# A change to a kernel

A Trainium2 kernel in raw Bass. Each change is traced through the code before it is run; then its result is given, and at the end why.

## The inputs

From the reference program:

~~~python
kernel_name = 'mk_hybrid_d1_jaxref_r8_f18a81'
~~~

The reference program's inputs, by name, type and shape:

~~~text
L0_attn_a_hidden_states: float32 [1, 2048, 256]
L0_attn_a_Wq_idx: float32 [256, 256]
L0_attn_a_bq_idx: float32 [256]
L0_attn_a_Wk_idx: float32 [256, 256]
L0_attn_a_bk_idx: float32 [256]
L0_attn_a_idx_w: float32 [4]
L0_attn_a_w_ctrl: float32 [256]
L0_attn_a_b_ctrl: float32 []
L0_attn_a_Wq: float32 [256, 3072]
L0_attn_a_W_dkv: float32 [256, 128]
L0_attn_a_kv_norm_w: float32 [64]
L0_attn_a_W_ukv: float32 [64, 4096]
L0_attn_a_Wo: float32 [2048, 256]
L0_attn_b_w_dkv: float32 [128, 256]
L0_attn_b_w_q: float32 [256, 256]
L0_attn_b_w_uk: float32 [256, 128]
L0_attn_b_w_uv: float32 [256, 128]
L0_attn_b_w_o: float32 [256, 256]
L0_ffn_gate_w: float32 [256, 8]
L0_ffn_w1: float32 [8, 256, 224]
L0_ffn_w2: float32 [8, 224, 256]
L0_ffn_w3: float32 [8, 256, 224]
L0_ffn_sw1: float32 [256, 224]
L0_ffn_sw2: float32 [224, 256]
L0_ffn_sw3: float32 [256, 224]
L0_ffn_expert_bias: float32 [8]
~~~

## The kernel

This version passes the check below. Parts that the changes do not touch are left out, as marked.

~~~python
from contextlib import ExitStack
import concourse.bass as bass
from concourse import mybir
F32 = mybir.dt.float32
F32R = mybir.dt.float32r
BF16 = mybir.dt.bfloat16
U32 = mybir.dt.uint32
I32 = mybir.dt.int32
ALU = mybir.AluOpType
ACT = mybir.ActivationFunctionType
AX = mybir.AxisListType
P = 128
S = 2048
D = 256
NT = S // P
KC = D // P
CH = 512
NCH = S // CH
LN_EPS = 1e-5
NEG = -1.0e9
HA, DN, DR, DV, RANK = 16, 128, 64, 128, 64
HALF = DR // 2
# ... lines 23 to 29 stand in the diff
SLOPE = 0.0625
KVB = 128
SCALE_B = float(DHB) ** -0.5
R_LO, R_HI2, R_ALIBI, R_MAX = 16, 32, 48, 49
HIDE = -1.0e30
# ... lines 35 to 50 left out
class Chain:
    def __init__(self, eng, sem):
        self.eng, self.sem, self.n = eng, sem, 0
    def step(self, ins):
        ins.then_inc(self.sem, 1)
        self.n += 1
    def wait(self, back=0):
        self.eng.wait_ge(self.sem, self.n - back if back else self.n)
class Phase(ExitStack):
# ... lines 60 to 62 left out
    def sb(self, name, shape, dt=F32):
        return self.enter_context(self.nc.sbuf_tensor(f"{self.tag}_{name}", shape, dt))
    def sem(self, name):
        self.used.append(self.enter_context(self.nc.semaphore(f"{self.tag}_{name}")))
# ... lines 67 to 75 left out
def layernorm(nc, tag, x, xT, bank, ident, mean, rstd, keep=None, gate_w=None, gate_in=None, logits=None, load=None):
    DEEP = 4
    with Phase(nc, tag) as phase:
        sb, sem = phase.sb, phase.sem
# ... lines 80 to 83 left out
        xn = [sb(f"xn{p}", [P, D]) for p in range(DEEP)] if keep is None else []
# ... lines 85 to 95 left out
        def normal(t):
            return xn[t % DEEP][:] if keep is None else keep[:, t, :]
        with nc.Block() as block:
# ... lines 99 to 103 left out
            def _(dve):
# ... lines 105 to 124 left out
                for t in range(NT):
                    if keep is None and t >= DEEP:
# ... lines 127 to 179 left out
def index_mask(nc, arg, x, xT, psum, bank, const, bias, bias_at, q_rows):
    with Phase(nc, "ix") as phase:
        sb, sem = phase.sb, phase.sem
# ... lines 183 to 195 left out
        with Phase(nc, "ixp") as inner:
# ... lines 197 to 215 left out
            with nc.Block() as block:
# ... lines 217 to 232 left out
                def _(pe):
                    pe.wait_ge(loaded, LOADS * 16)
                    for n in range(HI * NCH):
                        h, c = divmod(n, NCH)
# ... lines 237 to 248 left out
                def _(act):
                    act.wait_ge(loaded, LOADS * 16)
                    for n in range(HI * NCH):
                        h, c = divmod(n, NCH)
# ... lines 253 to 258 left out
                def _(dve):
                    chain = Chain(dve, dve_step)
                    dve.wait_ge(loaded, LOADS * 16)
                    for k in range(KC):
                        chain.step(nc.vector.tensor_copy(ctrl_wide[:, k, :], ctrl[:, k:k + 1].to_broadcast([P, P])))
                    chain.wait()
                    nc.vector.tensor_reduce(pooled[:], xT[:], AX.X, ALU.add).then_inc(pooled_ready, 1)
                    for n in range(HI * NCH):
                        h, c = divmod(n, NCH)
# ... lines 268 to 314 left out
def index_scores(nc, tag, g, xT, psum, w_q, b_q, q_stack, k_stack, k_lo, q_alone, relu, weight, scores, high, low):
# ... lines 316 to 319 left out
    def pair(h):
        return psum[:, h * WIDE:(h + 1) * WIDE]
    with Phase(nc, tag) as phase:
# ... lines 323 to 331 left out
        with nc.Block() as block:
# ... lines 333 to 350 left out
            def _(pe):
                for n in range(HI * QC):
                    c, h = divmod(n, HI)
                    for k in range(KC):
                        last = nc.tensor.matmul(pair(h)[:, c * CH:(c + 1) * CH], w_q[:, k, h, :, :].rearrange("p a d -> p (a d)"),
# ... lines 356 to 359 left out
                for u in range(UNITS):
                    t, half = divmod(u, HALVES)
                    if half == 0:
                        pe.wait_ge(staged, 2 * (t + 1))
                    for h in range(HI):
# ... lines 365 to 368 left out
                        for part, (queries, keys) in enumerate(((q_stack[:, h, t * P:(t + 1) * P], k_stack[:, h, :]),
                                                                (q_alone[t % 2][:, h, :], k_lo[:, h // 2, :]))):
                            for c in range(2):
                                cols = slice(half * WIDE + c * CH, half * WIDE + (c + 1) * CH)
                                last = nc.tensor.matmul(pair(h)[:, c * CH:(c + 1) * CH], queries, keys[:, cols],
# ... lines 374 to 376 left out
            def _(act):
                for n in range(HI * QC):
                    c, h = divmod(n, HI)
                    act.wait_ge(projected, n + 1)
                    nc.scalar.activation(q_stack[:, h, c * CH:(c + 1) * CH], pair(h)[:, c * CH:(c + 1) * CH], ACT.Identity,
                                         bias=b_q[:, h:h + 1]).then_inc(high_done, 1)
                for u in range(UNITS):
                    for h in range(HI):
# ... lines 385 to 387 left out
                        nc.scalar.activation(relu[:, h, :], pair(h), ACT.Relu).then_inc(relu_done, 1)
            @block.vector
            def _(dve):
                for n in range(HI * QC):
                    c, h = divmod(n, HI)
                    rows, cols = low(h), slice(c * CH, (c + 1) * CH)
                    dve.wait_ge(high_done, n + 1)
                    nc.vector.scalar_tensor_tensor(out=q_stack[rows, h, cols], in0=pair(h)[rows, c * CH:(c + 1) * CH],
                                                   scalar=b_q[rows, h:h + 1], in1=q_stack[rows, h, cols].bitcast(F32),
                                                   op0=ALU.add, op1=ALU.subtract).then_inc(low_done, 1)
                for u in range(UNITS):
                    t, half = divmod(u, HALVES)
# ... lines 400 to 408 left out
def index_threshold(nc, tag, g, arg, xT, bank, const, scores, kth, masked, junk_act, row, flag, aim, shift, places, best,
# ... lines 410 to 431 left out
    with Phase(nc, tag) as phase:
# ... lines 433 to 457 left out
        with nc.Block() as block:
            @block.sync
            def _(sp):
# ... lines 461 to 467 left out
                for n, name in enumerate(("cos_q", "sin_q", "neg_sin_q")):
                    sp.dma_start(rope[:, n], arg[name]).then_inc(rope_in, 16)
                for n in range(2 * PAIRS):
                    t, i = divmod(n, 2)
# ... lines 472 to 476 left out
            def _(pool):
                pool.wait_ge(rope_in, 3 * 16)
                for n in range(PAIRS):
                    cos = rope[:, 0, n, :].unsqueeze(1).unsqueeze(1).to_broadcast([P, HEADS, 2, HALF])
                    sin, neg_sin = (rope[:, m, n, :].unsqueeze(1).to_broadcast([P, HEADS, HALF]) for m in (1, 2))
# ... lines 482 to 561 left out
            def _(pe):
                pe.wait_ge(absorb_in, 2 * 16)
                for n in range(HG * KC):
                    h, c = divmod(n, KC)
# ... lines 566 to 592 left out
            def _(dve):
# ... lines 594 to 602 left out
                    one.step(tensor(at["step"], at["high"], at["low"], ALU.subtract))
# ... lines 604 to 611 left out
                    step(tensor(at["step"], at["at_lo"], at["at_hi"], ALU.subtract))
# ... lines 613 to 623 left out
                    step(tensor(at["step"], at["hi"], at["lo"], ALU.subtract))
                    wait()
                    step(tensor(at["step"], at["step"], at["part"], ALU.mult))
# ... lines 627 to 697 left out
                before = chain.n
                with dve.Fori(0, PROBES - 1) as r:
                    chain.n = r * PROBE_STEPS + before
                    count(r)
                    probe(first=False)
                chain.n = before + (PROBES - 1) * PROBE_STEPS
# ... lines 704 to 717 left out
                step(tensor(pick[:], places[:].unsqueeze(1).to_broadcast(wide), row["rank"][:].unsqueeze(2).to_broadcast(wide),
# ... lines 719 to 767 left out
def prepare_a(nc, arg, x, xT, bank, const, k_hi, k_lo, c_stack, w_out, nowhere):
    with Phase(nc, "pa") as phase:
        sb, sem = phase.sb, phase.sem
# ... lines 771 to 801 left out
        with nc.Block() as block:
# ... lines 803 to 847 left out
            def _(act):
# ... lines 849 to 866 left out
                nc.scalar.activation(nowhere[:], bank[5][:, 0:D], ACT.Copy)
            @block.vector
            def _(dve):
# ... lines 870 to 888 left out
                chain.step(nc.vector.tensor_tensor(sq[:], raw[:, :, 0:RANK],
                                                   rms[:].unsqueeze(2).to_broadcast([P, NT, RANK]), ALU.mult))
                chain.wait()
                nc.vector.tensor_tensor(keys[:, :, 0:RANK], sq[:],
                                        norm_w[:].unsqueeze(1).to_broadcast([P, NT, RANK]), ALU.mult).then_inc(keys_ready, 1)
# ... lines 894 to 901 left out
def attention_a(nc, arg, x, xT, bank, const, k_hi, k_lo, c_stack, bias, w_out, nowhere, q_rows):
    NG = HA // GH
    chunks = [(t + 4) // 4 for t in range(NT)]
    QB = [GH * sum(chunks[:t]) for t in range(NT + 1)]
    TB = [t * (t + 1) // 2 for t in range(NT + 1)]
    QN, TN = QB[NT], TB[NT]
    RING = 4
    DEEP = 4
    SUMS = 4
    with Phase(nc, "aa") as phase:
        sb, sem = phase.sb, phase.sem
# ... lines 913 to 918 left out
        pt_lo = [sb(f"pt_lo{n}", [P, GH * P], F32R) for n in range(RING)]
        out_t = sb("out_t", [P, GH * P])
        y_out = [sb(f"y_out{p}", [P, 2 * D]) for p in range(GH // 2)]
        chunk_max = [sb(f"chunk_max{p}", [P, GH, NCH]) for p in range(2)]
# ... lines 923 to 930 stand in the diff
        q_in = [sem(f"q_in{p}") for p in range(DEEP)]
        q_hi_done = sem("q_hi_done")
        q_lo_done = sem("q_lo_done")
        scores_ready = sem("scores_ready")
# ... lines 935 to 944 left out
        inv_done = sem("inv_done")
# ... lines 946 to 948 left out
        spread_done = sem("spread_done")
        x_added = sem("x_added")
        emptied = sem("emptied")
        no_key_set = sem("no_key_set")
# ... lines 953 to 986 stand in the diff
                def load(i, t):
                    g = i * NT + t
                    sp.wait_ge(q_lo_done, g + 1)
                    at = slice(g, g + 1) if isinstance(g, int) else bass.ds(g, 1)
                    sp.dma_start(q_row[t % DEEP][:], q_rows[at].rearrange("a p n -> p (a n)")).then_inc(q_in[t % DEEP], 16)
                with sp.Fori(0, NG) as i:
# ... lines 993 to 995 left out
            def _(pool):
                def split_queries(i, t):
                    pool.wait_ge(q_hi_done, i * NT + t + 1)
                    nc.gpsimd.tensor_tensor(q_lo[t % 2][:], q_row[t % DEEP][:], q_hi[t % 2][:].bitcast(F32),
                                            ALU.subtract).then_inc(q_lo_done, 1)
                def clear_empty(i, t):
# ... lines 1002 to 1021 stand in the diff
                        nc.gpsimd.tensor_tensor(x[:, t, :], spread[:], x[:, t, :], ALU.add).then_inc(nowhere_added, 1)
                        pool.wait_ge(nowhere_added, t + 1)
                    pool.wait_ge(y_taken, (g + SUMS) * (GH // 2) + pair + 1)
                    for h in range(2 * pair, 2 * pair + 2):
                        pool.wait_ge(x_added, g * GH + h + 4 * GH)
                        nc.gpsimd.tensor_tensor(x[:, t, :], y_out[pair][:, h % 2 * D:(h % 2 + 1) * D], x[:, t, :],
                                                ALU.add).then_inc(x_added, 1)
                def before():
                    pool.sem_inc(q_lo_done, DEEP)
                    pool.sem_inc(x_added, 4 * GH)
                    pool.sem_inc(inv_done, SUMS)
                    for t in range(2):
# ... lines 1034 to 1050 stand in the diff
                    g, n = i * NT + t, i * QN + QB[t] + h * chunks[t] + c
                    w = min(CH, (t + 1) * P - c * CH)
                    if h == 0 and c == 0:
                        pe.wait_ge(q_lo_done, g + 1 + DEEP)
                    pe.wait_ge(scores_out, n + 1)
                    out = score_bank[(QB[t] + h * chunks[t] + c) % 2]
                    cols, head = slice(c * CH, c * CH + w), slice(h * P, (h + 1) * P)
                    nc.tensor.matmul(out[:, 0:w], q_hi[t % 2][:, head], k_hi[:, cols], start=True, stop=False)
                    nc.tensor.matmul(out[:, 0:w], q_hi[t % 2][:, head], k_lo[:, cols], start=False, stop=False)
                    nc.tensor.matmul(out[:, 0:w], q_lo[t % 2][:, head], k_hi[:, cols], start=False,
                                     stop=True).then_inc(scores_ready, 1)
                def turn(i, t, j):
                    g, n = i * NT + t, i * TN + TB[t] + j
                    if j == 0:
                        pe.wait_ge(exp_done, g * GH + GH)
                    pe.wait_ge(pt_lo_done, n + 1)
                    for h in range(GH):
                        last = nc.tensor.transpose(turn_bank[(TB[t] + j) % RING][:, h * P:(h + 1) * P],
                                                   prob[t % 2][h][:, j * P:(j + 1) * P], const["ident"][:])
                    last.then_inc(turned, 1)
                def weigh(i, t, j):
                    g, n = i * NT + t, i * TN + TB[t] + j
                    out, ring = out_bank, (TB[t] + j) % RING
                    pe.wait_ge(pt_lo_done, n + 1 + RING)
                    if j == 0:
                        pe.wait_ge(kept, g + 1)
                    nc.tensor.matmul(out[:], c_stack[:, j, :], pt_hi[ring][:], start=j == 0, stop=j == t,
                                     skip_group_check=True)
                    nc.tensor.matmul(out[0:RANK, :], c_stack[:, j, 0:RANK], pt_lo[ring][:], start=False, stop=j == t,
                                     skip_group_check=True).then_inc(pv_done, 1)
                def leave(i, t, pair):
                    g = i * NT + t
                    pe.wait_ge(kept, g + 1 + 1)
                    pe.wait_ge(y_taken, (g + SUMS) * (GH // 2) + pair)
                    for h in range(2 * pair, 2 * pair + 2):
                        head = i * GH + h
                        last = nc.tensor.matmul(y_bank[:, h % 2 * D:(h % 2 + 1) * D], out_t[:, h * P:(h + 1) * P],
                                                w_out[:, head if isinstance(head, int) else bass.ds(head, 1), :],
                                                start=True, stop=True)
                    last.then_inc(y_ready, 1)
                def before():
                    pe.sem_inc(turned, TN)
                    pe.sem_inc(pv_done, RING)
                    pe.sem_inc(y_ready, GH // 2)
# ... lines 1095 to 1114 stand in the diff
                    act.wait_ge(q_in[t % DEEP], (i * (NT // DEEP) + t // DEEP + 1) * 16)
                    act.wait_ge(scores_ready, i * QN + (QB[t - 1] if t else QB[NT - 1] - QN) + QN)
                    nc.scalar.activation(q_hi[t % 2][:], q_row[t % DEEP][:], ACT.Copy).then_inc(q_hi_done, 1)
                def exponentials(i, t, h):
                    g, L = i * NT + t, (t + 1) * P
                    act.wait_ge(max_ready, g * GH + h + 1)
                    if h == 0:
                        act.wait_ge(total_turned, g + 1)
                    nc.scalar.activation(prob[t % 2][h][:, 0:L], prob[t % 2][h][:, 0:L], ACT.Exp,
                                         bias=neg_max[t % SUMS][:, h:h + 1],
                                         accum_out=total[t % SUMS][:, h:h + 1]).then_inc(exp_done, 1)
                def split_turned(i, t, j):
                    n = i * TN + TB[t] + j
                    act.wait_ge(turned, n + 1 + TN)
                    act.wait_ge(pv_done, n + 1)
                    nc.scalar.activation(pt_hi[(TB[t] + j) % RING][:], turn_bank[(TB[t] + j) % RING], ACT.Copy).then_inc(pt_hi_done, 1)
                def keep(i, t):
                    g = i * NT + t
                    act.wait_ge(pv_done, i * TN + TB[t + 1] + RING)
                    act.wait_ge(y_ready, (g + 1) * (GH // 2))
                    nc.scalar.activation(out_t[:], out_bank, ACT.Copy).then_inc(kept, 1)
                def take_out(i, t, pair):
                    g = i * NT + t
                    act.wait_ge(y_ready, (g + 1) * (GH // 2) + pair + 1)
                    act.wait_ge(x_added, (g - 1) * GH + 2 * pair + 2 + 4 * GH)
                    if pair == 0:
                        act.wait_ge(inv_done, g + 1 + SUMS)
                    for h in range(2 * pair, 2 * pair + 2):
                        half = slice(h % 2 * D, (h % 2 + 1) * D)
                        last = nc.scalar.activation(y_out[pair][:, half], y_bank[:, half], ACT.Copy,
                                                    scale=inv[t % SUMS][:, h:h + 1])
                    last.then_inc(y_taken, 1)
                def before():
                    act.sem_inc(kept, 1)
                    act.sem_inc(y_taken, SUMS * GH // 2)
                    for t in range(2):
# ... lines 1151 to 1171 stand in the diff
                    g, n = i * NT + t, i * QN + QB[t] + h * chunks[t] + c
                    w = min(CH, (t + 1) * P - c * CH)
                    if h == 0 and c == 0:
                        dve.wait_ge(inv_done, g + 1)
                        dve.wait_ge(turned, i * TN + (TB[t - 1] if t else TB[NT - 1] - TN) + TN)
                    dve.wait_ge(scores_ready, n + 1 + QN)
                    dve.sem_inc(take_go, 1)
                    nc.vector.tensor_tensor_reduce(prob[t % 2][h][:, c * CH:c * CH + w],
                                                   score_bank[(QB[t] + h * chunks[t] + c) % 2][:, 0:w],
                                                   bias[:, TRI[t] + c * CH:TRI[t] + c * CH + w], 1.0, -BIG, ALU.add, ALU.max,
                                                   chunk_max[t % 2][:, h, c:c + 1]).then_inc(scores_out, 1)
                    if c == chunks[t] - 1:
                        dve.wait_ge(scores_out, n + 1 + 2)
                        nc.vector.tensor_reduce(neg_max[t % SUMS][:, h:h + 1], chunk_max[t % 2][:, h, 0:c + 1], AX.X, ALU.max,
                                                negate=True).then_inc(max_ready, 1)
                def split_turned(i, t, j):
                    n = i * TN + TB[t] + j
                    ring = (TB[t] + j) % RING
                    dve.wait_ge(pt_hi_done, n + 1)
                    nc.vector.tensor_tensor(pt_lo[ring][:], turn_bank[(TB[t] + j) % RING], pt_hi[ring][:].bitcast(F32),
                                            ALU.subtract).then_inc(pt_lo_done, 1)
                def invert(i, t):
                    g = i * NT + t
                    dve.wait_ge(exp_done, g * GH + GH)
                    dve.wait_ge(y_taken, (g + 1) * (GH // 2))
                    nc.vector.reciprocal(inv[t % SUMS][:], total[t % SUMS][:]).then_inc(total_turned, 1)
                def before():
                    dve.sem_inc(scores_out, 2)
                    dve.sem_inc(pt_lo_done, RING)
# ... lines 1201 to 1214 stand in the diff
        w_dkv = sb("w_dkv", [P, KC, KVB])
        w_q = sb("w_q", [P, KC, D])
        w_uk = sb("w_uk", [P, D])
        w_uv = sb("w_uv", [P, D])
# ... lines 1219 to 1227 left out
        FIRST_Q, FIRST_K, FIRST_V, ALL = NCH, NCH + KC * NCH, NCH + 2 * KC * NCH, NCH + 2 * KC * NCH + NT // 2
        with nc.Block() as block:
# ... lines 1230 to 1245 left out
            def _(pe):
                pe.wait_ge(loaded, 4 * 16)
                for n in range(ALL):
# ... lines 1249 to 1257 left out
                    elif n < FIRST_K:
                        m, c = divmod(n - FIRST_Q, NCH)
# ... lines 1260 to 1262 left out
                    elif n < FIRST_V:
                        m, c = divmod(n - FIRST_K, NCH)
# ... lines 1265 to 1274 left out
            def _(act):
                for n in range(ALL):
# ... lines 1277 to 1280 left out
                    elif n < FIRST_V:
                        m, c = divmod((n - FIRST_Q) % (KC * NCH), NCH)
# ... lines 1283 to 1290 left out
            def _(dve):
                for n in range(FIRST_Q, FIRST_V):
                    m, c = divmod((n - FIRST_Q) % (KC * NCH), NCH)
# ... lines 1294 to 1299 left out
def attention_b(nc, arg, x, xT, psum, bank, const, stash, values):
    GB = 4
    NG = HB // GB
    DEEP, LATE = 4, 5
# ... lines 1304 to 1309 left out
    ALL = NG * NQ
    EVENTS = NG * NCH
    def order():
        steps = []
        def scores(m):
            return [("s", m, h) for h in (1, 0, 3, 2)] if m < ALL else []
        def turns(m):
            return [("turn", m // NQ * NCH + ENDS.index(m % NQ))] if 0 <= m < ALL and m % NQ in ENDS else []
        for m in range(LEAD):
            steps += scores(m) + turns(m - 1)
        for i in range(ALL + 3):
            fresh = scores(i + LEAD)
            for h in range(GB):
                if i < ALL:
                    steps.append(("t", i, h))
                steps += fresh[h:h + 1]
            if 1 <= i <= ALL:
                steps += [("weigh", i - 1, h) for h in range(GB)]
                if (i - 1) % NQ in ENDS:
                    steps.append(("keep", (i - 1) // NQ * NCH + ENDS.index((i - 1) % NQ)))
            steps += turns(i + LEAD - 1)
            if i >= 2 and (i - 2) % NQ in ENDS and (i - 2) // NQ < NG:
                steps.append(("flip", (i - 2) // NQ * NCH + ENDS.index((i - 2) % NQ)))
        return steps
    STEPS = order()
    SLOT = {what: n for n, what in enumerate(w for w in STEPS if w[0] in ("t", "turn", "flip"))}
    PIECE = {what: n for n, what in enumerate(w for w in STEPS if w[0] == "s")}
    SLOTS_USED, PAIRS = len(SLOT), len(PIECE) // 2
    with Phase(nc, "ab") as phase:
        sb, sem = phase.sb, phase.sem
        q_stack = [[sb(f"q_stack{p}{n}", [P, S], F32R) for n in range(2)] for p in range(2)]
        k_stack = [[sb(f"k_stack{p}{n}", [P, S], F32R) for n in range(2)] for p in range(2)]
        after = sb("after", [P, 2, 2, P], BF16)
# ... lines 1343 to 1347 left out
        neg_max = [sb(f"neg_max{p}", [4 * GB, P], F32R) for p in range(2)]
# ... lines 1349 to 1351 left out
        inv = [sb(f"inv{p}", [P, HB, 1]) for p in range(DEEP)]
# ... lines 1353 to 1368 left out
        inv_done = sem("inv_done")
# ... lines 1370 to 1381 left out
        with nc.Block() as block:
            @block.sync
            def _(sp):
# ... lines 1385 to 1400 left out
                for g in range(2, NG):
                    stage(g)
            @block.gpsimd
            def _(pool):
                pool.wait_ge(same_loaded, 16)
                for p in range(2):
                    for n in range(2):
                        for half in range(2):
                            for which, stack in enumerate((q_stack, k_stack)):
# ... lines 1410 to 1412 left out
                for e in range(EVENTS):
                    g, c = divmod(e, NCH)
                    pool.wait_ge(t_taken, SLOT[("turn", e)] + 1)
                    for h in range(GB):
                        at = base(h) + R_MAX
                        nc.gpsimd.dma_start(q_stack[g % 2][h // 2][at:at + 1, c * CH:(c + 1) * CH].bitcast(F32),
                                            neg_max[e % 2][4 * h:4 * h + 4, :].bitcast(F32)).then_inc(max_in[e % 2], 16)
            @block.tensor
            def _(pe):
                def score(m, h):
# ... lines 1423 to 1438 left out
                def turn_max(e):
                    slot = SLOT[("turn", e)]
# ... lines 1441 to 1463 left out
                def weigh(i, h):
                    g, (c, kb) = i // NQ, T_QUADS[i % NQ]
                    e, q0 = g * NCH + c, max(c * CH, kb * P)
                    w = (c + 1) * CH - q0
                    pe.wait_ge(t_taken, SLOT[("t", i, h)] + 1)
                    if kb == 0 and h == 0 and e >= 1:
                        pe.wait_ge(kept, e)
                    at = q0 - c * CH
                    last = nc.tensor.matmul(o_bank[32 * h:32 * h + DHB + 1, at:at + w], values[:, g * GB + h, kb, :],
                                            prob[i % 2][h][:, 0:w], start=kb == 0, stop=kb == 4 * c + 3,
                                            skip_group_check=True)
                    if h == GB - 1:
                        last.then_inc(pv_done, 1)
# ... lines 1477 to 1494 left out
                for what in STEPS:
                    if what[0] == "s":
                        score(*what[1:])
                    elif what[0] == "t":
                        transposed_score(*what[1:])
                    elif what[0] == "turn":
                        turn_max(what[1])
                    elif what[0] == "weigh":
                        weigh(*what[1:])
                    elif what[0] == "flip":
# ... lines 1505 to 1520 left out
            def _(act):
# ... lines 1522 to 1528 left out
                def negate(e):
                    slot = SLOT[("turn", e)]
# ... lines 1531 to 1533 left out
                    nc.scalar.activation(neg_max[e % 2][:], t_bank[slot % RING][0:4 * GB, 0:P], ACT.Copy,
                                         scale=-1.0).then_inc(t_taken, 1)
                def keep(e):
                    g, c = divmod(e, NCH)
                    act.wait_ge(pv_done, g * NQ + ENDS[c] + 1)
                    if e >= 2:
                        act.wait_ge(t_ready, SLOT[("flip", e - 2)] + 1)
                    nc.scalar.activation(o_rows[e % 2][:], o_bank, ACT.Copy).then_inc(kept, 1)
                def store_sums(e):
                    (g, c), slot = divmod(e, NCH), SLOT[("flip", e)]
# ... lines 1544 to 1548 left out
                for what in STEPS:
                    if what[0] == "t":
                        exponential(*what[1:])
                    elif what[0] == "turn":
                        negate(what[1])
                    elif what[0] == "keep":
                        keep(what[1])
                    elif what[0] == "flip":
# ... lines 1557 to 1564 left out
            def _(dve):
# ... lines 1566 to 1569 left out
                def maxima(m, h):
                    (t, part), piece = S_QUADS[m % NQ], PIECE[("s", m, h)]
                    pair, at = piece // 2, 4 * h + t % 4
# ... lines 1573 to 1575 left out
                    nc.vector.tensor_reduce(part_max[e % 2][:, at:at + 5:4, part], s_pair[pair % 2][:, :, 0:w],
                                            AX.X, ALU.max).then_inc(s_used, 1)
                    if m % NQ in ENDS and h == 2:
                        dve.wait_ge(s_used, pair + 1)
                        if e >= 2:
                            dve.wait_ge(t_ready, SLOT[("turn", e - 2)] + 1)
# ... lines 1582 to 1587 left out
                for t in range(NT + LATE):
                    p = t % DEEP
                    if t < NT:
                        nc.vector.reciprocal(inv[p][:], o_sums[:, t, :, DHB:]).then_inc(inv_done, 1)
# ... lines 1592 to 1595 left out
                    if t < NT:
                        dve.wait_ge(inv_done, t + 1)
                        if t >= DEEP:
                            dve.wait_ge(o_turned, t - DEEP + 1)
                        nc.vector.tensor_tensor(o[p].rearrange("p (h d) -> p h d", d=DHB), o_sums[:, t, :, 0:DHB],
                                                inv[p][:].to_broadcast([P, HB, DHB]), ALU.mult).then_inc(o_done, 1)
def experts(nc, tag, x, xT, xn, bank, const, router, w13, w2, shared_in, routed_in, rows, done, store=None):
    gate_w, prior, before, number, lane, code, trash = (router[name] for name in (
        "gate_w", "prior", "before", "number", "lane", "code", "trash"))
    ALL = NT + SLOTS
    DEEP = 4
# ... lines 1607 to 1609 left out
    with Phase(nc, tag) as phase:
        sb, sem = phase.sb, phase.sem
# ... lines 1612 to 1674 left out
        def routed_walk(eng, step):
            for n in range(8):
                step(NT // 4 + n // 4, n % 4, NT + n)
            with eng.Fori(NT // 4 + 2, ALL // 4) as i:
# ... lines 1679 to 1682 left out
        def there(like, lag, first=0, last=ALL):
            return first <= like - lag < last
        with nc.Block() as block:
# ... lines 1686 to 1723 left out
            def _(pe):
# ... lines 1725 to 1734 left out
                def count():
                    pe.wait_ge(chosen_done, 1)
                    nc.tensor.matmul(within, before[:], chosen[:].rearrange("p t e -> p (t e)"),
# ... lines 1738 to 1740 left out
                def invert(m):
                    pe.wait_ge(tagged_done, 2 * (m + 1))
                    for t in range(NT):
                        last = nc.tensor.matmul(bank[7][:, 0:2 * SLOTS], in_lane[:, m, t, :],
                                                tagged[:, m, t, :, :].rearrange("p a j -> p (a j)"),
                                                start=m == 0 and t == 0, stop=m == TOPK - 1 and t == NT - 1)
                    last.then_inc(inverted, 1)
# ... lines 1748 to 1769 left out
                def turn(n, tile):
                    pe.wait_ge(h_done, tile + 1 + 2)
                    pe.wait_ge(h_t_done, tile + 1)
                    for c in range(2):
                        last = nc.tensor.transpose(turn_bank[n % 2][0:HH, c * P:(c + 1) * P],
                                                   h[n % 2][:, c * HH:(c + 1) * HH], const["ident"][:])
                    last.then_inc(turned, 1)
# ... lines 1777 to 1784 left out
                def step(i, n, like):
                    tile = i * 4 + n
                    if there(like, 0, NT):
                        flip(i, n, tile)
                    if there(like, 1):
                        up(n + 1, tile - 1, like - 1)
                    if there(like, 2):
                        turn(n, tile - 2)
                    if there(like, 3):
                        down(n + 1, tile - 3, like - 3)
# ... lines 1795 to 1802 left out
                for tile in range(NT):
# ... lines 1804 to 1806 left out
                    for m in range(TOPK):
                        if tile == INVERT_AFTER[m]:
                            invert(m)
# ... lines 1810 to 1812 left out
            def _(act):
                act.sem_inc(h_t_done, 2)
                def step(i, n, like):
                    tile = i * 4 + n
                    if there(like, 0, NT):
# ... lines 1818 to 1821 left out
                    if there(like, 1):
# ... lines 1823 to 1826 left out
                        elif isinstance(i, int):
# ... lines 1828 to 1832 left out
                    if there(like, 2):
# ... lines 1834 to 1844 left out
            def _(dve):
# ... lines 1846 to 1849 left out
                def tile_step(i, n, like):
                    tile = i * 4 + n
                    if there(like, 1):
# ... lines 1853 to 1862 left out
                    if there(like, 3):
                        take(i + (n - 3) // 4, (n - 3) % 4, tile - 3, like - 3 < NT)
                def take(i, n, tile, shared):
                    y = y_bank[n % 2][:, 0:D]
                    dve.wait_ge(down_done, tile + 1 + 2)
                    if shared:
                        nc.vector.tensor_tensor(x[:, tile, :], x[:, tile, :], y, ALU.add).then_inc(y_taken, 1)
                    else:
                        if not isinstance(i, int) or i > NT // 4:
                            dve.wait_ge(stored[n], (i - NT // 4) * 16)
                        nc.vector.tensor_copy(rows_out[n][:], y).then_inc(y_taken, 1)
# ... lines 1874 to 1884 left out
                def spread(m):
                    flat = [P, NT, SLOTS]
                    step(tensor(in_tile[:, m], number[:].unsqueeze(1).to_broadcast(flat),
                                tile_of[:, m, :].unsqueeze(2).to_broadcast(flat), ALU.is_equal))
                    wait()
                    step(tensor(tagged[:, m, :, 0, :], in_tile[:, m], code[:, m, :].unsqueeze(2).to_broadcast(flat), ALU.mult))
                    tensor(tagged[:, m, :, 1, :], in_tile[:, m], gate[:, m, :].unsqueeze(2).to_broadcast(flat),
                           ALU.mult).then_inc(tagged_done, 1)
                def lanes(m):
                    flat = [P, NT, P]
                    tensor(in_lane[:, m], lane[:].unsqueeze(1).to_broadcast(flat),
                           slot[:, m, :].unsqueeze(2).to_broadcast(flat), ALU.is_equal).then_inc(tagged_done, 1)
# ... lines 1897 to 1900 left out
                tensor(prob[:], logits, top[:].unsqueeze(2).to_broadcast(wide), ALU.subtract).then_inc(shifted, 1)
# ... lines 1902 to 1906 left out
                step(tensor(prob[:], prob[:], top[:].unsqueeze(2).to_broadcast(wide), ALU.mult))
                wait()
                step(tensor(biased[:], prob[:], prior[:].unsqueeze(1).to_broadcast(wide), ALU.add))
                wait()
                shared(0)
                for e in range(E):
                    one = biased[:, :, e:e + 1]
                    n = e + 1
                    step(tensor(better[:, e, :, 0:n], one.to_broadcast([P, NT, n]), biased[:, :, 0:n], ALU.is_gt))
                    if n < E:
                        step(tensor(better[:, e, :, n:E], one.to_broadcast([P, NT, E - n]), biased[:, :, n:E], ALU.is_ge))
# ... lines 1918 to 1944 left out
                end, next_end = ends
                for far in (1, 2, 4):
                    step(tensor(next_end[:, far:], end[:, far:], end[:, :E - far], ALU.add))
                    step(copy(next_end[:, :far], end[:, :far]))
                    wait()
                    end, next_end = next_end, end
                shared(5)
                step(tensor(tiles[:], end[:], tiles[:], ALU.subtract))
# ... lines 1953 to 1957 left out
                step(tensor(place[:], place[:], tiles[:].unsqueeze(1).to_broadcast(wide), ALU.add))
# ... lines 1959 to 1973 left out
                spread(0)
# ... lines 1975 to 1977 left out
                spread(1)
# ... lines 1979 to 1982 left out
                step(tensor(passed[:], number[:].unsqueeze(2).to_broadcast(shape), end[:].unsqueeze(1).to_broadcast(shape), ALU.is_ge))
# ... lines 1984 to 2011 left out
def program(nc, arg, out):
    with ExitStack() as ctx:
        def sb(name, shape, dt=F32, scope=None):
            return (scope or ctx).enter_context(nc.sbuf_tensor(name, shape, dt))
# ... lines 2016 to 2041 left out
        with ExitStack() as a:
# ... lines 2043 to 2050 left out
            nowhere = sb("nowhere", [P, D], F32, a)
            prepare_a(nc, arg, x, xT, bank, const, k_hi, k_lo, c_stack, w_out, nowhere)
            attention_a(nc, arg, x, xT, bank, const, k_hi, k_lo, c_stack, bias, w_out, nowhere, q_rows)
        w13 = sb("w13", [P, KC, EE, 2 * HID])
        w2 = sb("w2", [HH, 2, EE, D])
        def router_tiles(tag, f):
            tile = {name: sb(f"{tag}_{name}", shape, F32, f) for name, shape in (
                ("gate_w", [P, KC, E]), ("prior", [P, E]), ("before", [P, P]), ("number", [P, SLOTS]), ("lane", [P, P]),
                ("code", [P, TOPK, NT]), ("trash", [P, SLOTS]))}
            return tile
        def load_router(sp, router, router_in):
            sp.dma_start(router["gate_w"][:], arg["gate_w"].rearrange("(c p) e -> p c e", p=P)).then_inc(router_in, 16)
            sp.dma_start(router["prior"][:], arg["expert_bias"].partition_broadcast(P)).then_inc(router_in, 16)
            sp.dma_start(router["before"][:], arg["before"]).then_inc(router_in, 16)
# ... lines 2065 to 2141 left out
    after = np.stack([np.where(col > row, HIDE, 0.0), np.where(row > col, HIDE, 0.0)])
# ... lines 2143 to 2157 left out
~~~

## The check

Each version is built for the chip and then run in the instruction-level simulator with its race detector on. The run must end, and the outputs must be finite and agree with the reference within bounds. A version can fail by a data race, a semaphore race, a deadlock, NaN or inf, wrong values, a read of memory that it has not written, or a refusal by the build. The simulator fills memory that was never written with NaN and refuses most reads of bytes that still belong to an earlier tile.

## Change 1, to the kernel above

~~~diff
--- before.py
+++ after.py
@@ -23,7 +23,7 @@
 HI, DI = 4, 64
 RMS_EPS = 1e-6
 GH = 4
-LAG, SPLIT_AT, SCORES_BY, Y_AT = 3, 0.4, 0.75, (0.1, 0.3)
+LAG, SPLIT_AT, SCORES_FROM, SCORES_BY, Y_AT, INVERT_AT = 3, 0.4, 0.5, 2.5, (1.1, 2.1), 0.9
 SCALE_A = 1.0 / float(DN + DR) ** 0.5
 HB = 16
 DHB = D // HB
@@ -923,8 +923,8 @@
         neg_max = [sb(f"neg_max{p}", [P, GH]) for p in range(SUMS)]
         total = [sb(f"total{p}", [P, GH]) for p in range(SUMS)]
         inv = [sb(f"inv{p}", [P, GH]) for p in range(SUMS)]
-        filled = [sb(f"filled{p}", [P, GH]) for p in range(2)]
-        empty = [sb(f"empty{p}", [P, 1]) for p in range(2)]
+        filled = [sb(f"filled{p}", [P, GH]) for p in range(SUMS)]
+        empty = [sb(f"empty{p}", [P, 1]) for p in range(SUMS)]
         no_key = sb("no_key", [P, 1])
         twice = sb("twice", [P, GH])
         spread = sb("spread", [P, D])
@@ -953,34 +953,37 @@
         nowhere_added = sem("nowhere_added")
         score_bank, turn_bank, out_bank = bank[0:2], bank[2:2 + RING], bank[6]
         y_bank = bank[7]
-        def plan(t, left, scored, split):
+        def events(last):
             todo = []
-            for j in range(t + 1):
-                todo.append((j / (t + 1), ("turn", j)))
-                todo.append(((j + LAG) / (t + 1) + 2e-6, ("weigh", j)))
-            if left:
-                todo += [(Y_AT[pair], ("y", pair)) for pair in range(GH // 2)]
-            if scored:
-                n = GH * chunks[(t + 1) % NT]
-                for k in range(n):
-                    todo.append(((k + 0.5) / n * SCORES_BY, ("score", *divmod(k, chunks[(t + 1) % NT]))))
-            if split:
-                todo.append((SPLIT_AT, ("split",)))
+            for t in range(NT):
+                for j in range(t + 1):
+                    todo.append((TB[t] + j, ("turn", t, j)))
+                    todo.append((TB[t] + j + LAG + 2e-6, ("weigh", t, j)))
+                end = TB[t] + t + LAG
+                todo.append((end + 3e-6, ("keep", t)))
+                todo.append((TB[t] + INVERT_AT, ("invert", t)))
+                todo += [(end + Y_AT[pair] if t < NT - 1 else TN + NT, ("y", t, pair)) for pair in range(GH // 2)]
+                if not last or t + 1 < NT:
+                    n = GH * chunks[(t + 1) % NT]
+                    span = max(0.1, t + 1 + SCORES_FROM - SCORES_BY)
+                    for k in range(n):
+                        todo.append((TB[t] - SCORES_FROM + (k + 0.5) / n * span,
+                                     ("score", t + 1, *divmod(k, chunks[(t + 1) % NT]))))
+                if not last or t + 2 < NT:
+                    todo.append((TB[t] + SPLIT_AT * (t + 1), ("split", t + 2)))
             return [what for _, what in sorted(todo, key=lambda one: one[0])]
         def behind(steps, lags):
-            mine = [(n + lags[what[0]], n, what) for n, what in enumerate(steps) if what[0] in lags]
+            begun = {what[1]: n for n, what in enumerate(steps) if what[0] == "turn" and what[2] == 0}
+            mine = [(min(n + lags[what[0]], begun.get(what[1], len(steps)) - 0.5) if what[0] == "score" else n + lags[what[0]],
+                     n, what) for n, what in enumerate(steps) if what[0] in lags]
             return [what for _, _, what in sorted(mine)]
-        def walk(eng, before, step, finish):
-            def passes(i, last):
-                for t in range(NT):
-                    ahead = [(i + (t + n) // NT, (t + n) % NT) for n in (1, 2)]
-                    there = [not last or t + n < NT for n in (1, 2)]
-                    step(i, t, ahead, plan(t, t > 0, *there))
-                finish(i)
+        def at(i, t):
+            return i + t // NT, t % NT
+        def walk(eng, before, run):
             before()
             with eng.Fori(0, NG - 1) as i:
-                passes(i, False)
-            passes(NG - 1, True)
+                run(i, events(False))
+            run(NG - 1, events(True))
         with nc.Block() as block:
             @block.sync
             def _(sp):
@@ -1002,20 +1005,20 @@
                     g = i * NT + t
                     pool.wait_ge(total_turned, g + 1 + SUMS)
                     nc.gpsimd.tensor_tensor(twice[:], neg_max[t % SUMS][:], neg_max[t % SUMS][:], ALU.add)
-                    nc.gpsimd.tensor_scalar(filled[t % 2][:], neg_max[t % SUMS][:], no_key[:, 0:1], None,
+                    nc.gpsimd.tensor_scalar(filled[t % SUMS][:], neg_max[t % SUMS][:], no_key[:, 0:1], None,
                                             ALU.is_lt).then_inc(filled_done, 1)
                     if isinstance(i, int):
-                        nc.gpsimd.tensor_scalar(empty[t % 2][:], neg_max[t % SUMS][:, 0:1], no_key[:, 0:1], None,
+                        nc.gpsimd.tensor_scalar(empty[t % SUMS][:], neg_max[t % SUMS][:, 0:1], no_key[:, 0:1], None,
                                                 ALU.is_ge).then_inc(emptied, 1)
                     pool.wait_ge(filled_done, g + 1)
-                    nc.gpsimd.tensor_tensor(inv[t % SUMS][:], inv[t % SUMS][:], filled[t % 2][:], ALU.mult).then_inc(inv_done, 1)
+                    nc.gpsimd.tensor_tensor(inv[t % SUMS][:], inv[t % SUMS][:], filled[t % SUMS][:], ALU.mult).then_inc(inv_done, 1)
                 def add(i, t, pair):
                     g = i * NT + t
                     if isinstance(i, int) and pair == 0:
                         pool.wait_ge(emptied, t + 1)
                         if t:
                             pool.wait_ge(nowhere_added, t)
-                        nc.gpsimd.tensor_tensor(spread[:], nowhere[:], empty[t % 2][:].to_broadcast([P, D]),
+                        nc.gpsimd.tensor_tensor(spread[:], nowhere[:], empty[t % SUMS][:].to_broadcast([P, D]),
                                                 ALU.mult).then_inc(spread_done, 1)
                         pool.wait_ge(spread_done, t + 1)
                         pool.wait_ge(x_added, g * GH + 4 * GH)
@@ -1034,17 +1037,15 @@
                         split_queries(0, t)
                     nc.gpsimd.memset(no_key[:], -0.5 * NEG).then_inc(no_key_set, 1)
                     pool.wait_ge(no_key_set, 1)
-                def step(i, t, ahead, steps):
-                    clear_empty(i, t)
-                    for what in behind(steps, {"split": 0, "y": 2}):
+                def run(i, steps):
+                    for what in behind(steps, {"split": 0, "invert": 1, "y": 2}):
                         if what[0] == "split":
-                            split_queries(*ahead[1])
+                            split_queries(*at(i, what[1]))
+                        elif what[0] == "invert":
+                            clear_empty(i, what[1])
                         else:
-                            add(i, t - 1, what[1])
-                def finish(i):
-                    for pair in range(GH // 2):
-                        add(i, NT - 1, pair)
-                walk(pool, before, step, finish)
+                            add(i, *what[1:])
+                walk(pool, before, run)
             @block.tensor
             def _(pe):
                 def score(i, t, h, c):
@@ -1095,20 +1096,17 @@
                     pe.sem_inc(scores_ready, QN)
                     for h in range(GH):
                         score(0, 0, h, 0)
-                def step(i, t, ahead, steps):
+                def run(i, steps):
                     for what in steps:
                         if what[0] == "score":
-                            score(*ahead[0], *what[1:])
+                            score(*at(i, what[1]), *what[2:])
                         elif what[0] == "turn":
-                            turn(i, t, what[1])
+                            turn(i, *what[1:])
                         elif what[0] == "weigh":
-                            weigh(i, t, what[1])
+                            weigh(i, *what[1:])
                         elif what[0] == "y":
-                            leave(i, t - 1, what[1])
-                def finish(i):
-                    for pair in range(GH // 2):
-                        leave(i, NT - 1, pair)
-                walk(pe, before, step, finish)
+                            leave(i, *what[1:])
+                walk(pe, before, run)
             @block.scalar
             def _(act):
                 def split_queries(i, t):
@@ -1151,21 +1149,19 @@
                         split_queries(0, t)
                     for h in range(GH):
                         exponentials(0, 0, h)
-                def step(i, t, ahead, steps):
-                    for what in behind(steps, {"split": 0, "score": 4, "turn": 0, "y": 2}):
+                def run(i, steps):
+                    for what in behind(steps, {"split": 0, "score": 4, "turn": 0, "keep": 0, "y": 2}):
                         if what[0] == "split":
-                            split_queries(*ahead[1])
+                            split_queries(*at(i, what[1]))
                         elif what[0] == "turn":
-                            split_turned(i, t, what[1])
+                            split_turned(i, *what[1:])
+                        elif what[0] == "keep":
+                            keep(i, what[1])
                         elif what[0] == "y":
-                            take_out(i, t - 1, what[1])
-                        elif what[2] == chunks[ahead[0][1]] - 1:
-                            exponentials(*ahead[0], what[1])
-                    keep(i, t)
-                def finish(i):
-                    for pair in range(GH // 2):
-                        take_out(i, NT - 1, pair)
-                walk(act, before, step, finish)
+                            take_out(i, *what[1:])
+                        elif what[3] == chunks[what[1] % NT] - 1:
+                            exponentials(*at(i, what[1]), what[2])
+                walk(act, before, run)
             @block.vector
             def _(dve):
                 def take(i, t, h, c):
@@ -1201,14 +1197,15 @@
                     dve.sem_inc(total_turned, SUMS)
                     for h in range(GH):
                         take(0, 0, h, 0)
-                def step(i, t, ahead, steps):
-                    invert(i, t)
-                    for what in behind(steps, {"score": 0, "turn": 3}):
+                def run(i, steps):
+                    for what in behind(steps, {"score": 0, "turn": 3, "invert": 0}):
                         if what[0] == "score":
-                            take(*ahead[0], *what[1:])
+                            take(*at(i, what[1]), *what[2:])
+                        elif what[0] == "turn":
+                            split_turned(i, *what[1:])
                         else:
-                            split_turned(i, t, what[1])
-                walk(dve, before, step, lambda i: None)
+                            invert(i, what[1])
+                walk(dve, before, run)
 def prepare_b(nc, arg, xT, bank, stash, values):
     with Phase(nc, "pb") as phase:
         sb, sem = phase.sb, phase.sem
~~~

### Trace

1. Diff in order.
 - Constants: `SCORES_FROM`, `INVERT_AT` are new; `SCORES_BY`, `Y_AT` change.
 - `filled`, `empty` go from 2 slots to `SUMS` = 4.
 - `plan` becomes `events`, one sorted list per pass over all 16 tiles, with `keep` and `invert` as events. `behind` caps a score's lag. `at` replaces `ahead`.
 - Pool: slots `t % SUMS`; `clear_empty` becomes the `invert` event, lag 1.
 - PE, ACT, DVE: `run` replaces `step`/`finish`. Touched: banks 0-7, `prob`, `q_hi`/`q_lo`, `neg_max`, `total`, `inv`, `out_t`, `y_out`. The semaphore waits inside the helpers are unchanged.

2. The list by hand. TB = 0, 1, 3, 6, 10. Index: 0-3 score(1); 4 turn(0,0); 5 split(2) at 0.4; 6-9 score(2) at 0.51 to 0.59; 10 invert(0); 11 turn(1,0); 12 split(3); 13 invert(1); 14 turn(1,1); 15-16 score(3); 17 turn(2,0); 18 weigh(0,0); 19 keep(0); 20-21 score(3); 22 invert(2); 23 turn(2,1); 24 weigh(1,0); 25 y(0,0) at 4.1; 26 split(4); 27 turn(2,2); 28 weigh(1,1); 29 keep(1) at 5.000003; 30 y(0,1) at 5.1; 31-32 score(4); 33 turn(3,0); 34 weigh(2,0).

3. Do scores now overwrite `prob` too early? For t up to 14, scores of tile t+1 start between TB[t] - 0.5 and TB[t], before the turns of tile t. `take` waits `turned` at `i * TN + TB[t - 1] + TN`, with TN preset: every turn up to tile t-2, the slot's last reader. For tile 2 that is turn(0,0), PE index 4, ahead of score(2) at 6. For t = 0 the bound `TB[NT-1] - TN` means tile 14 of the previous group. The last turn of tile t-1 sits at TB[t] - 1 generally, so the wait can be met.

4. Queries. score(2) needs `q_lo_done` 2 + 1 + 4, so split(2) complete; split(2) is index 5 with lag 0 on ACT and Pool. ACT's split(2) waits `scores_ready` up to QB[1], the scores of tile 0, issued in `before` or in the previous pass. For larger t, split(t+1) is at TB[t-1] + 0.4t, at most TB[t] - 0.6, so it precedes score(t+1). Reuse of `q_hi[t % 2]` keeps the same guard, and `q_lo` is written only after that `q_hi_done`.

5. Is `exponentials` late for its turn? ACT's key is `min(n + 4, begun - 0.5)`, and scores of tile t+1 end by TB[t+1] - 2.5 (or at about TB[t] - 0.4 for short spans), so n is below `begun`. Tile 2: keys 10-13, with turn(2,0) at 17. Equal capped keys sort by n, so `exp_done` still counts heads in order. For tile 16, `begun.get` yields the list length; its score events are in this pass's list, so all four exponentials stay in the pass before turn(0,0) of the next group.

6. Ring of four. PE turn n waits `pt_lo_done` for n-4; DVE's split_turned(n-4) has key index + 3, while turn n is at least four indices later. ACT's split waits `pv_done` for weigh n-4, which lies at n - 1 + 2e-6, before turn n. weigh n needs DVE's split n, and at least three later turns lie between. TN = 136 is a multiple of 4, so the banks continue across passes.

7. Output bank. weigh(t+1,0), at TB[t+1] + 3 + 2e-6, waits `kept` for tile t; keep(t) is about one unit earlier, after weigh(t,t). Bank 6 is therefore not restarted before ACT has copied it, which also honours the Trainium skill's PSUM page: guard by bank between engines.

8. Suspicion: keep(1) precedes y(0,1). keep(1) needs `y_ready` 4, hence leave(0,1), PE index 30. leave(0,1) needs `y_taken` 9 from take_out(0,0). On ACT that has key 25 + 2 = 27, tied with turn(2,2) and winning by smaller n, so it runs before keep(1) at 29. PE reaches 30 before weigh(2,0) at 34, the one that waits on keep(1). No cycle. For t = 2, keep is at 8 and y(1,1) at 7.1; the margin grows after that. For t = 0 the preset, or the previous pass, supplies it.

9. take_out(0,0) also needs `inv_done` 5: clear_empty(0), Pool key 11, after split(2) at 5. It waits invert(0), DVE key 10, whose `exp_done` belongs to tile 0, already done. In general invert(t) lies after `begun[t]`, hence after every exponential of t. Its `y_taken` wait, tile g-4, is met: y(0,1) at 5.1 against invert(4) at 10.9.

10. Slot reuse at depth four. `neg_max`: take(g) waits `inv_done` g + 1, clear_empty(g-4), itself after that tile's exponentials. `total`: exponentials wait `total_turned` g + 1, invert(g-4). `empty`: invert(2) at 3.9 precedes y(0,0) at 4.1, so two slots would clash; with four, clear_empty(4) follows 10.9 while `spread` for tile 0 is finished and waited for via `spread_done`. `filled` is read by the `inv` product before its slot recurs. The four added tiles hold 40 bytes per partition.

11. Pool head-of-line: can an add block a split that ACT needs? add has key idx + 2, the same as take_out. Any exponential ahead of take_out has a score index of at most idx + 1, and its split has a smaller index, so Pool has already issued it.

12. Last trip. y(15) is at 152, after keep(15) at 138.000003; the stable sort keeps pair 0 first. leave(15,1) waits take_out(15,0), with no keep between. With `last`, scores stop at tile 15 and splits at 15. `at(i,16)` gives (i+1, 0), so n and g match the old indices. Counters still receive in-order increments from the same engines, so no new semaphore ambiguity appears. `behind` tests `what[2] == 0` for turns only, and its tuples have unique n.

13. Weighing: the helper waits cover every moved access, and no cycle was found. The riskiest is keep(1) before leave(0,1), closed by the y lag of 2 in ACT's `behind`; next is `empty`, closed by `% SUMS`. A pass is the forecast, with some doubt left for a cross-engine cycle at untraced tiles.

Verdict before the run: it passes the check (chance of passing: 84 in 100).

### Result

The version passed the check.

## Why change 1 passed

A near version failed with a data race:

~~~text
RaceCondition: Single-core race (core 0)
READ(aa_empty0) without proper synchronization with prior op WRITE(aa_empty0) which is Pool instruction #576, but this READ is only synchronized with Pool instructions through #575.
Prior Instruction I-5587 :  PL TensorScalarPtr out=[dt.float32@aa_empty0_set:[[1, 128], [1, 1]]] in=[dt.float32@aa_neg_max2_set:[[4, 128], [1, 1]], dt.float32@aa_no_key_set:[[1, 128], [1, 1]]] op0=AluOpType.is_ge reverse0=False op1=AluOpType.bypass reverse1=False apply_transpose=False is_tensor_scalar_addr=False is_scalar_tensor_tensor=False is_tensor_tensor_scan=False negate_second_output=False  update:S[aa_emptied]++1
[cut]
~~~

From that version to this one:

~~~diff
--- before.py
+++ after.py
@@ -924,6 +924,6 @@
         total = [sb(f"total{p}", [P, GH]) for p in range(SUMS)]
         inv = [sb(f"inv{p}", [P, GH]) for p in range(SUMS)]
-        filled = [sb(f"filled{p}", [P, GH]) for p in range(2)]
-        empty = [sb(f"empty{p}", [P, 1]) for p in range(2)]
+        filled = [sb(f"filled{p}", [P, GH]) for p in range(SUMS)]
+        empty = [sb(f"empty{p}", [P, 1]) for p in range(SUMS)]
         no_key = sb("no_key", [P, 1])
         twice = sb("twice", [P, GH])
@@ -1006,11 +1006,11 @@
                     pool.wait_ge(total_turned, g + 1 + SUMS)
                     nc.gpsimd.tensor_tensor(twice[:], neg_max[t % SUMS][:], neg_max[t % SUMS][:], ALU.add)
-                    nc.gpsimd.tensor_scalar(filled[t % 2][:], neg_max[t % SUMS][:], no_key[:, 0:1], None,
+                    nc.gpsimd.tensor_scalar(filled[t % SUMS][:], neg_max[t % SUMS][:], no_key[:, 0:1], None,
                                             ALU.is_lt).then_inc(filled_done, 1)
                     if isinstance(i, int):
-                        nc.gpsimd.tensor_scalar(empty[t % 2][:], neg_max[t % SUMS][:, 0:1], no_key[:, 0:1], None,
+                        nc.gpsimd.tensor_scalar(empty[t % SUMS][:], neg_max[t % SUMS][:, 0:1], no_key[:, 0:1], None,
                                                 ALU.is_ge).then_inc(emptied, 1)
                     pool.wait_ge(filled_done, g + 1)
-                    nc.gpsimd.tensor_tensor(inv[t % SUMS][:], inv[t % SUMS][:], filled[t % 2][:], ALU.mult).then_inc(inv_done, 1)
+                    nc.gpsimd.tensor_tensor(inv[t % SUMS][:], inv[t % SUMS][:], filled[t % SUMS][:], ALU.mult).then_inc(inv_done, 1)
                 def add(i, t, pair):
                     g = i * NT + t
@@ -1019,5 +1019,5 @@
                         if t:
                             pool.wait_ge(nowhere_added, t)
-                        nc.gpsimd.tensor_tensor(spread[:], nowhere[:], empty[t % 2][:].to_broadcast([P, D]),
+                        nc.gpsimd.tensor_tensor(spread[:], nowhere[:], empty[t % SUMS][:].to_broadcast([P, D]),
                                                 ALU.mult).then_inc(spread_done, 1)
                         pool.wait_ge(spread_done, t + 1)
~~~

The place most easily broken is the `empty` flag in the last group, where `isinstance(i, int)` holds. `clear_empty` became the `invert` event and now runs further ahead of `add`. invert(2) sits at 3 + 0.9 = 3.9 and y(0,0) at 3 + 1.1 = 4.1; the Pool keys are 23 and 27. So `clear_empty` of tile 2 is issued before `add` of tile 0 reads its flag.

With two slots both tiles use `empty0`. `pool.wait_ge(emptied, t + 1)` for tile 0 asks for only 1, so it does not cover tile 2's write. The message fits: the write to `aa_empty0` reads `aa_neg_max2`, so its tile is 2 modulo `SUMS`. The cut message does not name the reader; it is likely tile 0's `spread` product, since only for t = 0 does invert(t+2), at TB[t+1] + t + 2.9, precede y(t,0), at TB[t+1] + 3.1. That read would also be meant for tile 0's flag and not tile 2's (not run).

`empty[t % SUMS]` puts tile 2 in `empty2`. The next writer of `empty0` is tile 4, at 10.9, after the wait on `spread_done`. The rule comes from the code and message: a wait or an explicit drain must cover the slot's latest writer. The earlier kernel called `clear_empty(i, t)` and then added tile t - 1, so two slots sufficed.

On a chip. No chip run of this version is shown, and a pass in the simulator leaves that open.

The trace in hindsight. The forecast was right. Step 10 decided it: it names invert(2) at 3.9 before y(0,0) at 4.1, the clash of two slots, and the four slots that end it.

Step 6 is false in "at least three later turns lie between". `TN` is 136, so for n = 133, 134 and 135 only 2, 1 and 0 turns remain in the pass. This is harmless: `weigh` still waits on `pt_lo_done`, and DVE's remaining splits do not wait on those weighs.

The positions, keys and preset counts in the other steps recount correctly. The pass settles step 13's doubt about a cross-engine cycle for the simulator only. No step rests on left-out lines.

To carry over. When a producer is moved further ahead of its consumer in a software pipeline, count for the first short tiles how many producers, from the one whose data is read on, run before each read, and check that the buffer has that many slots and that the wait covers the slot's latest writer.
